# A change to a kernel

A Trainium2 kernel in raw Bass. Each change is traced through the code before it is run; then its result is given, and at the end why.

## The inputs

From the reference program:

~~~python
kernel_name = 'mk_xattn_ffn_d1_seqx_r4_a66b46'
~~~

The reference program's inputs, by name, type and shape:

~~~text
x: float32 [2, 1024, 256]
ctx_1024: float32 [2, 154, 256]
L0_xattn_proj_q: float32 [16, 256, 64]
L0_xattn_bias_q: float32 [1, 16, 1, 64]
L0_xattn_proj_k: float32 [16, 256, 64]
L0_xattn_bias_k: float32 [1, 16, 1, 64]
L0_xattn_proj_v: float32 [16, 256, 64]
L0_xattn_bias_v: float32 [1, 16, 1, 64]
L0_xattn_w_out: float32 [256, 1024]
L0_ffn_w_gate: float32 [704, 256]
L0_ffn_w_up: float32 [704, 256]
L0_ffn_w_down: float32 [256, 704]
~~~

## The kernel

This version passes the check below. Parts that the changes do not touch are left out, as marked.

~~~python
from contextlib import ExitStack
import numpy as np
import concourse.bass as bass
from concourse import mybir
ALU = mybir.AluOpType
ACT = mybir.ActivationFunctionType
AX = mybir.AxisListType
F32 = mybir.dt.float32
F16 = mybir.dt.float16
I32 = mybir.dt.int32
P = 128
B, N, D = 2, 1024, 256
L = 154
H, DK = 16, 64
F = 704
# ... lines 16 to 20 left out
KC = D // P
STEPS = N // P
PAIRS = H // 2
# ... lines 24 to 33 left out
HEADS_LAG = 5
PROJ_LAG = 10
HID_LAG = HEADS_LAG + 1
# ... lines 37 to 40 left out
GU = F // 2
# ... lines 42 to 48 left out
WS = 16.0
OUT = 1.0 / (WS * WS)
XS = 1.0 / DK ** 0.5
FS = 32.0
# ... lines 53 to 59 left out
def shift(i, s, d):
    return i + (s + d) // 2, (s + d) % 2
def peeled(i, n):
    return isinstance(i, int) and i == n
def last_tile(i, s):
    return peeled(i, STEPS - 1) and s == 1
def exists(i):
    return not isinstance(i, int) or 0 <= i < STEPS
def wait(eng, sem, value):
    if not isinstance(value, int) or value > 0:
        eng.wait_ge(sem, value)
# ... lines 71 to 75 left out
def xattn_ffn_kernel(nc, x, ctx_in, proj_q, bias_q, proj_k, bias_k, proj_v, bias_v, w_out,
                     w_gate, w_up, w_down, out):
    with ExitStack() as ctx:
        def sb(name, shape, dt):
            return ctx.enter_context(nc.sbuf_tensor(name, shape, dt))
        def sem(name):
            return ctx.enter_context(nc.semaphore(name))
# ... lines 83 to 90 left out
        q_odd = sb("q_odd", [P, 2, PAIRS, B * P], F16)
        bv = sb("bv", [1, H * DK], F32)
        wot_h = sb("wot_h", [P, PAIRS, D], F16)
        wot_l = sb("wot_l", [P, PAIRS, D], F16)
        wffn = sb("wffn", [P, WALL], F32)
        ident = sb("ident", [P, P], F32)
# ... lines 97 to 101 left out
        MEAN, RSTD, SHIFT = 8, 9, 10
        xnT_even = sb("xnT_even", [P, B, 2, KC, P], F16)
# ... lines 104 to 110 left out
        A2 = KC * W1 + 4 * D + F + FC * D + 2 * FP_ + 2 * FP_ + 2 * D
# ... lines 112 to 114 left out
        def halves(part, n):
            return (part.bitcast(F16)[:, j * n:(j + 1) * n] for j in range(2))
# ... lines 117 to 122 left out
        ctx_rows = a2[0:L // 2, ROWS0:ROWS0 + 2 * B * D].rearrange("p (j d) -> p j d", j=2 * B)
        assert ROWS0 + 2 * B * D <= A2
        bv_raw = arena[0:1, 4 * RAW - 4 * D:4 * RAW]
# ... lines 126 to 128 left out
        xsplit = arena[:, RAW + 512:RAW + 512 + 2 * D].bitcast(F16).rearrange("p (s a n) -> p s a n", s=2, a=2)
# ... lines 130 to 134 left out
        XN0 = 4 * RAW - 4 * D
        assert HID0 + 2 * QH <= XN0
        xnorm = arena[:, XN0:XN0 + 2 * D].rearrange("p (s n) -> p s n", s=2)
        xq = arena[:, XN0 + 2 * D:XN0 + 4 * D].rearrange("p (s n) -> p s n", s=2)
# ... lines 139 to 141 left out
        split = [part[:, k * TURN:(k + 1) * TURN].bitcast(F16)
                 for part in (a2[:, AT0:A2], arena[:, 4 * RAW:5 * RAW]) for k in range(2)]
        QT0 = 5 * RAW
        assert QT0 + 2 * WSLICE <= 6 * RAW
# ... lines 146 to 151 stand in the diff
            assert cursor[0] <= A2
            return a2[:, cursor[0] - n:cursor[0]]
        w1_h, w1_l = (take(KC * W1 // 2).bitcast(F16).rearrange("p (c n) -> p c n", c=KC) for _ in range(2))
        x_tmp = (take(2 * D), None, take(2 * D))
        silu = take(F)
        wdT = take(FC * D).bitcast(F16).rearrange("p (c n) -> p c n", c=FC)
        hq = take(2 * FP_).rearrange("p (s n) -> p s n", s=2)
        hT_h, hT_l = (take(FP_).bitcast(F16).rearrange("p (s n) -> p s n", s=2) for _ in range(2))
        y = take(2 * D).rearrange("p (s n) -> p s n", s=2)
# ... lines 161 to 165 left out
        hid = over(2 * F).rearrange("p (s n) -> p s n", s=2)
# ... lines 167 to 169 left out
        blk_x = sb("blk_x", [P, 4, 2 * D // BLOCK], F32)
        ps = ctx.enter_context(nc.psum_tensor("ps", [P, 8, 512], F32))
        PROJ_BANK = 6
        HT_BANK, D_BANK, XT_BANK = 4, 6, 7
        RING = 6
        ld_ctx, ld_k, ld_v, ld_o = sem("ld_ctx"), sem("ld_k"), sem("ld_v"), sem("ld_o")
        ld_x0, ld_x, ld_q, ld_ffn, ld_bias = sem("ld_x0"), sem("ld_x"), sem("ld_q"), sem("ld_ffn"), sem("ld_bias")
        ident_zero, ident_ready = sem("ident_zero"), sem("ident_ready")
        ones_ready, pad_zero = sem("ones_ready"), sem("pad_zero")
        bias_ready = sem("bias_ready")
        w_scaled, w_high, w_low = sem("w_scaled"), sem("w_high"), sem("w_low")
        job_mm, job_high, job_low = sem("job_mm"), sem("job_high"), sem("job_low")
        stats_done, ln_step = sem("stats_done"), sem("ln_step")
        task_mm, task_high, task_low = sem("task_mm"), sem("task_high"), sem("task_low")
        xn_ready, rows_hi, rows_lo, rows_done = sem("xn_ready"), sem("rows_hi"), sem("rows_lo"), sem("rows_done")
        scored, max_done = sem("scored"), sem("max_done")
        exp_done, rinv_ready = sem("exp_done"), sem("rinv_ready")
        p_high, p_low = sem("p_high"), sem("p_low")
        hid_high, hid_low = sem("hid_high"), sem("hid_low")
        turned = [sem("turned%d" % j) for j in range(QUADS)]
        proj_mm, proj_done = sem("proj_mm"), sem("proj_done")
        ctx_wide, v_zero = sem("ctx_wide"), sem("v_zero")
        bv_scaled, bv_high, bv_low, ld_bv = sem("bv_scaled"), sem("bv_high"), sem("bv_low"), sem("ld_bv")
        wscaled, wlowered, wvalued = sem("wscaled"), sem("wlowered"), sem("wvalued")
        wmagic, wsummed, wgrid, wq_done = sem("wmagic"), sem("wsummed"), sem("wgrid"), sem("wq_done")
# ... lines 195 to 201 stand in the diff
        hq_last = sem("hq_last")
        LAST_STEPS = 6
        ht_mm, ht_high, ht_low = sem("ht_mm"), sem("ht_high"), sem("ht_low")
        down_mm, y_ready = sem("down_mm"), sem("y_ready")
        stored = [sem("stored0"), sem("stored1")]
# ... lines 207 to 227 left out
        def query_tasks(i):
            return [("q", i, p) for p in range(0, PAIRS, pairs_of(i))]
# ... lines 230 to 233 left out
        def tasks_of(n):
            out = [t for i in range(1, STEPS) for t in query_tasks(i) if query_at(i, t[2]) == n]
# ... lines 236 to 240 left out
            out += [("xq", 0)] if n == 61 else []
            return out
        TASKS = [("x", 0)] + query_tasks(0)
        for n in range(SLOTS):
            TASKS += tasks_of(n)
        BODY = len(TASKS)
        TAIL = {0: [("h", 59), ("h", 60), ("w", W1_JOBS)], 1: [("h", 61), ("h", 62), ("w", W1_JOBS + 1)],
# ... lines 248 to 250 left out
        for n in sorted(TAIL):
            TASKS += TAIL[n]
        TASK_AT = {t: n for n, t in enumerate(TASKS)}
        HIGH_AT = {t: n for n, t in enumerate(t for t in TASKS if t[0] != "h")}
        def task_bank(n):
            if n == 0: return 7
            if n <= QUADS: return 6 + (n - 1) % 2
            return (4, 5, 7)[n % 3] if n < BODY else 4 + n % 2
        def user_before(n):
            before = [m for m in range(n) if task_bank(m) == task_bank(n)]
            return before[-1] if before else None
        def task_out(t):
            return ps[:, task_bank(TASK_AT[t]), :]
# ... lines 264 to 288 left out
        def heads_of(part, c):
            return part[:, c].rearrange("p (h k) -> p h k", h=H)
# ... lines 291 to 299 left out
        def queries(i):
            return q_odd[:, :] if i % 2 else q_even
        def rows_turned(i):
            return xnT_odd if i % 2 else xnT_even
        def part_of(j, part):
            return split[j][:, part * CHUNK:(part + 1) * CHUNK]
        def hid_part(n, part):
            return split[(n + HID_LAG) % QUADS][:, 2 * CHUNK + part * QH:2 * CHUNK + (part + 1) * QH]
        w_tiles = wffn[:, 0:W1T * D].rearrange("p (j d) -> p j d", j=W1T)
        wd_tiles = wffn[:, W1T * D:WALL].rearrange("p (r f) -> p r f", r=KC)
        block = ctx.enter_context(nc.Block())
        @block.sync
        def _(sp):
            sp.dma_start(ctx_rows, ctx_in.rearrange("b (s p) d -> p (b s) d", p=L // 2)).then_inc(ld_ctx, 16)
            for j, bias in enumerate((bias_q, bias_k)):
                sp.dma_start(bias_rows[j * PAIRS:(j + 1) * PAIRS, :],
                             bias.rearrange("o (a u) z k -> (o a) (u z k)", u=2)).then_inc(ld_bias, 16)
            def load_proj(name, w, s):
                sp.dma_start(raw[name].rearrange("p (h n) -> p h n", h=H),
                             w.rearrange("h (p c) k -> p h (c k)", c=KC)).then_inc(s, 16)
            load_proj("k", proj_k, ld_k)
            for v in range(2):
                sp.dma_start(xs[:, v, 0], x[0, rows_of(0, v)]).then_inc(ld_x0, 16)
            sp.dma_start(bv_raw, bias_v.rearrange("o h z k -> o (h z k)")).then_inc(ld_bv, 16)
            load_proj("q", proj_q, ld_q)
            for b in range(B):
                pairs = x[b].rearrange("(i v p) d -> v p i d", v=2, p=P)
                first = 1 if b == 0 else 0
                for v in range(2):
                    sp.dma_start(xs[:, v, b * STEPS // B + first:(b + 1) * STEPS // B], pairs[v, :, first:]).then_inc(ld_x, 16)
            load_proj("v", proj_v, ld_v)
            sp.dma_start(raw["o"].rearrange("p (r n) -> p r n", r=KC),
                         w_out.rearrange("(r p) n -> p r n", p=P)).then_inc(ld_o, 16)
            full, rest = F // P, F % P
            sp.dma_start(w_tiles[:, 0:full], w_gate[0:full * P, :].rearrange("(j p) d -> p j d", p=P)).then_inc(ld_ffn, 16)
            sp.dma_start(w_tiles[0:rest, full], w_gate[full * P:F, :]).then_inc(ld_ffn, 16)
            sp.dma_start(w_tiles[rest:P, full], w_up[0:P - rest, :]).then_inc(ld_ffn, 16)
            sp.dma_start(w_tiles[:, full + 1:], w_up[P - rest:F, :].rearrange("(j p) d -> p j d", p=P)).then_inc(ld_ffn, 16)
            sp.dma_start(wd_tiles, w_down.rearrange("(r p) f -> p r f", p=P)).then_inc(ld_ffn, 16)
            def turn(n):
                j, h = n % QUADS, n - HID_LAG
                if n < SLOTS: sp.wait_ge(p_low, n + 1)
                if h >= 0: sp.wait_ge(hid_low, h + 1)
                if n >= RING_P: sp.wait_ge(task_mm, TASK_AT[("h", n - RING_P)] + 1)
                if h >= RING_P: sp.wait_ge(proj_mm, h - RING_P + 1)
                at = slice(0 if n < SLOTS else 2 * CHUNKS, 2 * CHUNKS + (4 if h >= 0 else 0))
                sp.dma_start_transpose(pT[:, n % RING_P, at], split[j][:, at.start * P:at.stop * P]).then_inc(turned[j], 16)
            def turn_rows(i):
                sp.wait_ge(rows_lo, 2 * (i - 1))
                if i >= 2: sp.wait_ge(task_mm, TASK_AT[query_tasks(i - 2)[-1]] + 1)
                sp.dma_start_transpose(rows_turned(i).rearrange("p s a c n -> p (s a c) n"),
                                       xsplit.rearrange("p s a n -> p (s a n)")).then_inc(rows_done, 16)
            for n in range(SLOTS + HID_LAG):
                turn(n)
                for i in range(2, STEPS):
                    if rows_low_at(i, 1) == n + 1: turn_rows(i)
            def store(i):
# ... lines 357 to 363 stand in the diff
        @block.tensor
        def _(pe):
            def three(o, a_h, a_l, b_h, b_l, start, stop):
                pe.matmul(o, a_h, b_h, start=start, stop=False)
                pe.matmul(o, a_h, b_l, start=False, stop=False)
                return pe.matmul(o, a_l, b_h, start=False, stop=stop)
            def free(n):
                before = [m for m in range(n) if bank_of(m) == bank_of(n)]
                if before:
                    wait(pe, job_low, before[-1] + 1)
            pe.wait_ge(ident_ready, 1)
            pe.wait_ge(ld_bias, 32)
            pe.transpose(bank(J_BIAS)[:, 0:2 * PAIRS], bias_rows[:, :],
                         ident[0:2 * PAIRS, 0:2 * PAIRS]).then_inc(job_mm, 1)
            pe.wait_ge(ld_ctx, 16)
            rows = ctx_rows.rearrange("p j (d c) -> p j c d", c=KC)
            for c in range(KC):
                for j in range(2 * B):
                    last = pe.transpose(bank(J_CTX + c)[:, j * L // 2:(j + 1) * L // 2], rows[:, j, c],
                                        ident[0:L // 2, 0:L // 2])
# ... lines 384 to 386 left out
            for p in range(PAIRS):
                free(J_K + p)
                for c in range(KC):
                    last = three(bank(J_K + p)[:, 0:B * L], wk_h[:, c, p * P:(p + 1) * P],
# ... lines 391 to 393 left out
            def next_task(t):
                before = user_before(TASK_AT[t])
                if before is not None: pe.wait_ge(task_low, before + 1)
                return task_out(t)
            def turn_o(n):
# ... lines 399 to 401 left out
                for k in range(2):
                    for r in range(KC):
                        last = pe.transpose(o[:, (2 * k + r) * P:(2 * k + r + 1) * P],
                                            wo[:, r, (2 * n + k) * P:(2 * n + k + 1) * P], ident[:, :])
                last.then_inc(task_mm, 1)
            def values(b, n):
                o = next_task(("v", b, n))
                def fourth(part, a):
                    return part.rearrange("p (j r k) -> p r j k", r=4, k=DK)[:, a]
                for u, (chunk, a) in enumerate(parts_of_values(n)):
                    out_u = o[:, u * 256:(u + 1) * 256].rearrange("p (j k) -> p j k", k=DK)
                    keys = slice(chunk * P % LP, chunk * P % LP + P)
                    for c in range(KC):
                        three(out_u, cT_h[:, c, b, keys], cT_l[:, c, b, keys], fourth(wv_h[:, c], a), fourth(wv_l[:, c], a),
# ... lines 416 to 418 left out
                last.then_inc(task_mm, 1)
            def heads(n):
# ... lines 421 to 423 left out
                if i % (STEPS // B) == 0 and s == 0 and j == 0:
                    pe.wait_ge(task_low, TASK_AT[("v", b, 3)] + 1)
# ... lines 426 to 435 left out
                last.then_inc(task_mm, 1)
            def project(n):
# ... lines 438 to 440 left out
                if n < QUADS: pe.wait_ge(task_low, TASK_AT[("wo", n)] + 1)
                if s == 0 and j == 0: wait(pe, proj_done, i)
# ... lines 443 to 450 left out
            def turn_x(i):
# ... lines 452 to 456 left out
                last.then_inc(task_mm, 1)
            def query(i, p0):
                if i < 2:
                    pe.wait_ge(task_low, TASK_AT[("x", i)] + 1)
# ... lines 461 to 464 left out
                for k in range(pairs_of(i)):
                    p = p0 + k
                    for c in range(KC):
                        last = three(o[:, k * 256:(k + 1) * 256], wq_h[:, c, p * P:(p + 1) * P], wq_l[:, c, p * P:(p + 1) * P],
                                     v[:, :, 0, c], v[:, :, 1, c], c == 0, c == KC - 1)
                last.then_inc(task_mm, 1)
            def score(m):
                i, s, j = place(m)
                if s == 0:
                    pe.wait_ge(task_low, TASK_AT[("q", i, 2 * j + 2 - pairs_of(i))] + 1)
                wait(pe, exp_done, m - 1)
                q_h, q_l = (queries(i)[:, part] for part in range(2))
                for k in range(2):
                    p = 2 * j + k
                    for n, (q, kt) in enumerate(((q_h, kT_h), (q_h, kT_l), (q_l, kT_h))):
                        for u in range(2):
                            r = slice(u * DK, (u + 1) * DK)
                            last = pe.matmul(ps[:, 2 * (j % 2) + u, k * L:(k + 1) * L], q[r, p, s * P:(s + 1) * P],
                                             kt[r, batch(i), p], start=n == 0, stop=n == 2)
                last.then_inc(scored, 1)
            def turn_xq_first():
                pe.wait_ge(xq_done, 1)
                o = next_task(("xq", 0))
                for s in range(B):
                    for c in range(KC):
                        last = pe.transpose(o[:, (2 * s + c) * P:(2 * s + c + 1) * P], xq[:, s, c * P:(c + 1) * P], ident[:, :])
                last.then_inc(task_mm, 1)
            def turn_weights(n):
# ... lines 493 to 495 left out
                if kind == "w1":
                    for k in range(min(4, W1T - j0)):
                        last = pe.transpose(o[:, k * P:(k + 1) * P], w_tiles[:, j0 + k, c * P:(c + 1) * P], ident[:, :])
                else:
                    for k in range(2):
                        m = min(P, F - (j0 + k) * P)
                        for r in range(KC):
                            last = pe.transpose(o[0:m, k * D + r * P:k * D + (r + 1) * P],
                                                wd_tiles[:, r, (j0 + k) * P:(j0 + k) * P + m], ident[:, :])
                last.then_inc(task_mm, 1)
            def task(t):
# ... lines 507 to 511 left out
                if t[0] == "xq": turn_xq_first()
# ... lines 513 to 521 left out
            for t in query_tasks(0):
                query(0, t[2])
            pe.wait_ge(job_low, J_END)
            for n in range(SLOTS):
                score(n)
# ... lines 527 to 543 stand in the diff
                    pe.wait_ge(task_low, TASK_AT[("xq", 0)] + 1)
# ... lines 545 to 551 stand in the diff
            def turn_h(i, s):
                t = 2 * i + s
                if last_tile(i, s):
                    pe.wait_ge(hq_last, LAST_STEPS)
                else:
                    pe.wait_ge(hq_done, t + 1)
                if t == 0: pe.wait_ge(pad2_zero, 2)
                if ht_bank(i, s) == HT_BANK:
                    wait(pe, ht_low, t - 2 if last_tile(i, s) else t)
                else:
                    pe.wait_ge(hid_ready, 2 * STEPS)
                for c in range(FC):
                    last = pe.transpose(ps[:, ht_bank(i, s) + c // 4, (c % 4) * P:(c % 4 + 1) * P],
                                        hq[:, s, c * P:(c + 1) * P], ident[:, :])
                last.then_inc(ht_mm, 1)
            def down(i, s):
# ... lines 568 to 570 left out
                wait(pe, y_ready, t)
                pe.matmul(ps[:, D_BANK, 0:D], ident_y[:, :], xs[:, s, i], start=True, stop=False)
                for c in range(FC):
                    last = three(ps[:, D_BANK, 0:D], hT_h[:, s, c * P:(c + 1) * P], hT_l[:, s, c * P:(c + 1) * P],
                                 wdT[:, c, 0:D], wdT[:, c, D:2 * D], False, c == FC - 1)
                last.then_inc(down_mm, 1)
            def ffn(i):
# ... lines 578 to 584 stand in the diff
                        project(n)
                    if (i, s) == (1, 1): pe.wait_ge(task_low, len(TASKS))
                    if (i, s) == (2, 0): pe.wait_ge(proj_done, STEPS)
                    if exists(summed[0]): down(*summed)
                    if exists(turned[0]): turn_h(*turned)
# ... lines 590 to 599 left out
        def _(act):
            def split_part(name, high, scale, c):
                act.activation(heads_of(high, c), by_chunk(name)[:, c], ACT.Copy, scale=scale).then_inc(w_high, 1)
            def split_proj(name, high, scale):
                for c in range(KC):
                    split_part(name, high, scale, c)
            for c in range(KC):
                act.wait_ge(job_mm, J_CTX + c + 1)
                act.activation(cT_h[:, c, :, 0:L], bank(J_CTX + c)[:, 0:B * L].rearrange("p (b n) -> p b n", b=B),
                               ACT.Copy).then_inc(job_high, 1)
# ... lines 610 to 612 left out
            act.activation(bv_raw, bv_raw, ACT.Copy, scale=WS).then_inc(bv_scaled, 1)
            act.wait_ge(bv_scaled, 1)
            act.activation(bv_h, bv_raw, ACT.Copy).then_inc(bv_high, 1)
# ... lines 616 to 625 left out
            def x_high(i):
                act.activation(rows_turned(i)[:, :, 0].rearrange("p s c n -> p s (c n)"),
                               task_out(("x", i)).rearrange("p (s n) -> p s n", s=B), ACT.Copy).then_inc(task_high, 1)
            def o_high(t):
                o = task_out(t)
                if t[0] == "wo":
                    n = t[1]
                    act.activation(wot_h[:, 2 * n:2 * n + 2].rearrange("p a d -> p (a d)"), o, ACT.Copy,
                                   scale=WS).then_inc(task_high, 1)
                else:
                    act.wait_ge(v_zero, 2 + sum(len(rows_of_part(*t)) for t in PARTS))
                    for u, (c, a) in enumerate(parts_of_values(t[2])):
                        for at in rows_of_part(c, a):
                            last = act.activation(v_h[at, t[1], :, PARTS.index((c, a)), 0:DK],
                                                  o[at, u * 256:(u + 1) * 256].rearrange("p (j k) -> p j k", k=DK), ACT.Copy)
                    last.then_inc(task_high, 1)
            def q_high(i, p0):
                o = task_out(("q", i, p0))
# ... lines 644 to 646 left out
                last.then_inc(task_high, 1)
            def weights_high(n):
                kind, c, j0 = WT_JOBS[n]
                o = task_out(("w", n))
                if kind == "w1":
                    w = min(4, W1T - j0) * P
                    last = act.activation(w1_h[:, c, j0 * P:j0 * P + w], o[:, 0:w], ACT.Copy, scale=-FS)
                else:
                    act.wait_ge(pad2_zero, 1)
                    for k in range(2):
                        m = min(P, F - (j0 + k) * P)
                        last = act.activation(wdT[0:m, j0 + k, 0:D], o[0:m, k * D:(k + 1) * D], ACT.Copy, scale=-FS)
                last.then_inc(task_high, 1)
            def high(t):
                if t[0] == "h": return
                act.wait_ge(task_mm, TASK_AT[t] + 1)
                if t[0] == "x": x_high(t[1])
                elif t[0] == "q": q_high(t[1], t[2])
# ... lines 665 to 671 stand in the diff
                i, s, j = place(n)
                act.wait_ge(max_done, n + 1)
                wait(act, p_low, n - 3)
                for k in range(4):
                    h = 4 * j + k
                    last = act.activation(prob[:, j, k * LP:k * LP + L],
                                          ps[:, 2 * (j % 2) + k % 2, (k // 2) * L:(k // 2 + 1) * L],
                                          ACT.Exp, bias=negmax[:, s, h:h + 1])
                last.then_inc(exp_done, 1)
            def high_p(n):
                j = n % QUADS
                act.wait_ge(exp_done, n + 1)
                wait(act, turned[j], 16 * (n // QUADS))
                act.activation(part_of(j, 0), prob[:, j], ACT.Copy).then_inc(p_high, 1)
            def high_hid(n):
                m = n + HID_LAG
                act.wait_ge(task_low, TASK_AT[("h", n)] + 1)
                wait(act, turned[m % QUADS], 16 * (m // QUADS))
                act.activation(hid_part(n, 0), hidden_f[:, n % 2], ACT.Copy).then_inc(hid_high, 1)
            def magnitude_h(i, s):
                v, _, m = h_tmp[s]
                act.wait_ge(hvalued, 2 * i + s + 1)
                act.activation(m, v, ACT.Abs, scale=GRID).then_inc(hmagic, 1)
            def magnitude_x(i):
                v, _, m = x_tmp
                act.wait_ge(xvalued, i + 1)
                act.activation(m, v, ACT.Abs, scale=GRID).then_inc(xmagic, 1)
            def normalised(dst, i, done):
                for s in range(B):
                    last = act.activation(dst[:, s], xs[:, s, i], ACT.Identity,
                                          bias=ln[:, SHIFT, bass.ds(s * STEPS + i, 1)],
                                          scale=ln[:, RSTD, bass.ds(s * STEPS + i, 1)])
                last.then_inc(done, 1)
            def rows_normal(i):
                if i >= 3: act.wait_ge(rows_lo, 2 * (i - 2))
                if i == 2: act.wait_ge(task_mm, TASK_AT[("x", 1)] + 1)
                for s in range(B):
                    last = act.activation(xn[:, s].rearrange("p (c d) -> p d c", c=KC),
                                          xs[:, s, i].rearrange("p (d c) -> p d c", c=KC), ACT.Identity,
                                          bias=ln[:, SHIFT, s * STEPS + i:s * STEPS + i + 1],
                                          scale=ln[:, RSTD, s * STEPS + i:s * STEPS + i + 1])
                last.then_inc(xn_ready, 1)
            def rows_high(i):
                act.wait_ge(xn_ready, i + 1)
                if i >= 3: act.wait_ge(rows_done, 16 * (i - 2))
                act.activation(xsplit[:, :, 0], xn, ACT.Copy).then_inc(rows_hi, 1)
# ... lines 718 to 727 stand in the diff
                if n >= HEADS_LAG + 2: high_hid(n - HEADS_LAG - 2)
                for t in tasks_of(n):
                    if t[0] == "q": high(t)
                exps(n)
# ... lines 732 to 739 left out
                if m == 4 and 0 < i <= W_STEPS:
                    act.wait_ge(wvalued, 2 * i)
                    act.activation(wtmp[1], wtmp[0], ACT.Abs, scale=GRID).then_inc(wmagic, 1)
# ... lines 743 to 752 left out
            for t in query_tasks(0)[1:]:
# ... lines 754 to 757 left out
                slot(n)
            high_p(SLOTS - 1)
            high_hid(HID_BODY)
            high_hid(HID_BODY + 1)
# ... lines 762 to 768 stand in the diff
                               ACT.Copy, scale=-HS).then_inc(ht_high, 1)
            def y_copy(i, s):
                act.wait_ge(down_mm, 2 * i + s + 1)
                wait(act, stored[s], 16 * i)
                act.activation(y[:, s], ps[:, D_BANK, 0:D], ACT.Copy, scale=1.0 / (HS * FS)).then_inc(y_ready, 1)
            def ffn(i):
                for s in range(B):
# ... lines 776 to 782 stand in the diff
                        if t[0] == "h": high_hid(t[1])
                    if exists(shift(i, s, -1)[0]): magnitude_h(*shift(i, s, -1))
                    if exists(turned[0]): h_high(*turned)
                    if exists(summed[0]): y_copy(*summed)
                    if peeled(i, LATE - 3) and s == 1: act.wait_ge(ln_step, 2 * LN_ROWS + 2 * LN_STEPS)
                    if s == 1 and exists(i + 2): magnitude_x(i + 2)
# ... lines 789 to 801 left out
        def _(dve):
            dve.wait_ge(job_mm, J_BIAS + 1)
            for n, scale in enumerate((XS, 1.0)):
                last = dve.tensor_scalar(biasT[:, n * PAIRS:(n + 1) * PAIRS], bank(J_BIAS)[:, n * PAIRS:(n + 1) * PAIRS],
                                         scale, None, ALU.mult)
            last.then_inc(bias_ready, 1)
            dve.wait_ge(bias_ready, 1)
            dve.tensor_scalar(ln[:, 7, 0:1], biasT[:, 0:1], 1.0, None, ALU.mult).then_inc(job_low, 1)
            for c in range(KC):
                dve.wait_ge(job_high, c + 1)
                dve.tensor_tensor(cT_l[:, c, :, 0:L], bank(J_CTX + c)[:, 0:B * L].rearrange("p (b n) -> p b n", b=B),
                                  cT_h[:, c, :, 0:L], ALU.subtract).then_inc(job_low, 1)
            dve.wait_ge(ld_k, 16)
            for c in range(KC):
                dve.wait_ge(w_high, c + 1)
                last = dve.scalar_tensor_tensor(heads_of(wk_l, c), by_chunk("k")[:, c], 1.0, heads_of(wk_h, c),
                                                ALU.mult, ALU.subtract)
# ... lines 819 to 822 left out
            def layernorm(t0, t1, base, parts=range(2 + NEWTON)):
# ... lines 824 to 831 left out
                if 0 in parts:
                    done(dve.tensor_tensor(r[0], st[:, 1], st[:, 4], ALU.add), False)
                    done(dve.tensor_tensor(r[1], st[:, 1], st[:, 4], ALU.subtract), False)
                    done(dve.tensor_tensor(r[2], st[:, 2], st[:, 5], ALU.add))
                    done(dve.tensor_scalar(r[MEAN], r[0], 0.5, None, ALU.mult), False)
                    done(dve.scalar_tensor_tensor(r[3], r[1], 0.25, r[1], ALU.mult, ALU.mult), False)
                    done(dve.tensor_scalar(r[4], r[2], 1.0 / D, EPS, ALU.mult, ALU.add))
                    done(dve.tensor_tensor(r[5], r[4], r[3], ALU.add))
                if 1 in parts:
                    done(dve.tensor_scalar(r[6].bitcast(I32), r[5].bitcast(I32), 1, None, ALU.logical_shift_right))
                    done(dve.tensor_scalar(r[RSTD].bitcast(I32), r[6].bitcast(I32), -1.0, float(0x5F375A00), ALU.mult, ALU.add))
# ... lines 843 to 851 left out
            def o_low(t):
                o = task_out(t)
                if t[0] == "wo":
                    n = t[1]
                    dve.scalar_tensor_tensor(wot_l[:, 2 * n:2 * n + 2].rearrange("p a d -> p (a d)"), o, WS,
                                             wot_h[:, 2 * n:2 * n + 2].rearrange("p a d -> p (a d)"),
                                             ALU.mult, ALU.subtract).then_inc(task_low, 1)
                else:
# ... lines 860 to 865 left out
                    last.then_inc(task_low, 1)
# ... lines 867 to 879 left out
            def scale_proj(name, ld):
                dve.wait_ge(ld, 16)
                dve.tensor_scalar(raw[name], raw[name], WS, None, ALU.mult).then_inc(w_scaled, 1)
            for p in range(PAIRS):
                dve.wait_ge(job_high, J_K + p)
                dve.scalar_tensor_tensor(kT_l[:, :, p], bank(J_K + p)[:, 0:B * L].rearrange("p (b n) -> p b n", b=B),
                                         biasT[:, PAIRS + p:PAIRS + p + 1], kT_h[:, :, p], ALU.add,
                                         ALU.subtract).then_inc(job_low, 1)
            def q_low(i, p0):
                o = task_out(("q", i, p0))
                for k in range(pairs_of(i)):
                    p = p0 + k
                    last = dve.scalar_tensor_tensor(queries(i)[:, 1, p], o[:, k * 256:(k + 1) * 256], biasT[:, p:p + 1],
                                                    queries(i)[:, 0, p], ALU.add, ALU.subtract)
                last.then_inc(task_low, 1)
            def row_max(n):
                i, s, j = place(n)
                dve.wait_ge(scored, n + 1)
                v = ps[:, 2 * (j % 2):2 * (j % 2) + 2, 0:PW].rearrange("p u (k n) -> p u k n", k=2)
                dve.tensor_reduce(negmax[:, s, 4 * j:4 * j + 4].rearrange("p (k u) -> p u k", k=2), v, AX.X, ALU.max,
                                  negate=True).then_inc(max_done, 1)
            def per_head(n):
                return task_out(("h", n))[:, 0:4 * HB].rearrange("p (r k) -> p r k", r=4)
            def inverse(n):
                dve.wait_ge(task_mm, TASK_AT[("h", n)] + 1)
                dve.reciprocal(rinv[:, n % 2].unsqueeze(2), per_head(n)[:, :, DK:DK + 1]).then_inc(rinv_ready, 1)
            def scale_hid(n):
                dve.wait_ge(rinv_ready, n + 1)
                wait(dve, hid_low, n - 1)
                dve.tensor_tensor(hidden_f[:, n % 2].rearrange("p (r k) -> p r k", r=4), per_head(n)[:, :, 0:DK],
                                  rinv[:, n % 2].unsqueeze(2).to_broadcast([P, 4, DK]), ALU.mult).then_inc(task_low, 1)
            def add_attention(i):
                dve.wait_ge(proj_mm, 8 * (i + 1))
                xv = xs[:, :, i]
                dve.scalar_tensor_tensor(xv, ps[:, PROJ_BANK, :].rearrange("p (s d) -> p s d", s=2), OUT, xv,
                                         ALU.mult, ALU.add).then_inc(proj_done, 1)
# ... lines 916 to 918 left out
            def block_scales(src, r, done, t):
                amax, scale, inv = r
                dve.tensor_reduce(amax, blocks(src), AX.X, ALU.max, apply_absolute_value=True).then_inc(done, 1)
                dve.wait_ge(done, 3 * t + 1)
                dve.tensor_scalar(scale, amax, SIXTH, 1e-12, ALU.mult, ALU.max).then_inc(done, 1)
                dve.wait_ge(done, 3 * t + 2)
                dve.reciprocal(inv, scale).then_inc(done, 1)
            def weights_low(n):
                kind, c, j0 = WT_JOBS[n]
                o = task_out(("w", n))
                if kind == "w1":
                    w = min(4, W1T - j0) * P
                    last = dve.scalar_tensor_tensor(w1_l[:, c, j0 * P:j0 * P + w], o[:, 0:w], -FS,
                                                    w1_h[:, c, j0 * P:j0 * P + w], ALU.mult, ALU.subtract)
                else:
                    for k in range(2):
                        m = min(P, F - (j0 + k) * P)
                        last = dve.scalar_tensor_tensor(wdT[0:m, j0 + k, D:2 * D], o[0:m, k * D:(k + 1) * D], -FS,
                                                        wdT[0:m, j0 + k, 0:D], ALU.mult, ALU.subtract)
                last.then_inc(task_low, 1)
            def x_low(i):
                h, l = (rows_turned(i)[:, :, part].rearrange("p s c n -> p s (c n)") for part in range(2))
                dve.tensor_tensor(l, task_out(("x", i)).rearrange("p (s n) -> p s n", s=B), h, ALU.subtract).then_inc(task_low, 1)
            def low(t):
                if t[0] == "h":
                    scale_hid(t[1])
                    return
                dve.wait_ge(task_high, HIGH_AT[t] + 1)
                if t[0] == "x": x_low(t[1])
                elif t[0] == "q": q_low(t[1], t[2])
# ... lines 949 to 956 stand in the diff
                dve.wait_ge(xnormed, i + 1)
                block_scales(both(xnorm), [blk_x[:, r] for r in range(3)], xscaled, i)
            def minus_grid(tmp, summed, done, t):
                v, _, m = tmp
                dve.scalar_tensor_tensor(v, m, 1.5 * GRID, v, ALU.max, ALU.add).then_inc(summed, 1)
                dve.wait_ge(summed, t + 1)
                dve.scalar_tensor_tensor(v, m, 1.5 * GRID, v, ALU.max, ALU.subtract).then_inc(done, 1)
# ... lines 964 to 973 stand in the diff
                    dve.wait_ge(wmagic, w + 1)
                    dve.scalar_tensor_tensor(v, m, 1.5 * GRID, v, ALU.max, ALU.add).then_inc(wsummed, 1)
                else:
                    dve.wait_ge(wsummed, w + 1)
                    dve.scalar_tensor_tensor(v, m, 1.5 * GRID, v, ALU.max, ALU.subtract).then_inc(wgrid, 1)
            def slot(n):
# ... lines 980 to 991 left out
                if w is not None:
                    if m == 1:
                        if w == 0: dve.wait_ge(ld_ffn, 80)
                        wait(dve, wq_done, 2 * w)
# ... lines 996 to 1023 left out
            for t in query_tasks(0)[0:2]:
# ... lines 1025 to 1027 left out
            for t in query_tasks(0)[2:]:
                low(t)
            for n in range(SLOTS):
                slot(n)
            inverse(SLOTS - 1 - HEADS_LAG)
            for t in tasks_of(SLOTS - 1):
                low(t)
# ... lines 1035 to 1041 stand in the diff
                wait(dve, hq_done, t - 1)
                dve.wait_ge(hid_ready, t + 1)
                block_scales(hid[:, s], [blk_h[:, s, r] for r in range(3)], hscaled, t)
            def grid_h(i, s):
                dve.wait_ge(hmagic, 2 * i + s + 1)
                minus_grid(h_tmp[s], hsummed, hgrid, 2 * i + s)
            def quantise_last(i, s):
# ... lines 1049 to 1055 left out
                then(dve.tensor_tensor(blocks(v), blocks(hid[:, s]), spread(blk_h[:, s, 2]), ALU.mult), 1)
                then(dve.tensor_scalar(e.bitcast(I32), v.bitcast(I32), 0x7F800000, None, ALU.bitwise_and), 2)
                then(dve.tensor_scalar(m, e, 1.0, MAGIC, ALU.max, ALU.mult), 3)
                then(dve.scalar_tensor_tensor(e, v, BELOW, m, ALU.mult, ALU.add), 4)
                dve.wait_ge(ht_mm, t - 1)
                then(dve.tensor_tensor(e, m, e, ALU.subtract), 5)
                then(dve.tensor_tensor(blocks(hq[:, s, 0:F]), blocks(e), spread(blk_h[:, s, 1]), ALU.mult), LAST_STEPS)
            def h_low(i, s):
                dve.wait_ge(ht_high, 2 * i + s + 1)
                dve.scalar_tensor_tensor(hT_l[:, s], ht_banks(i, s), -HS, hT_h[:, s], ALU.mult, ALU.subtract).then_inc(ht_low, 1)
            def ffn(i):
                for s in range(B):
                    if s == 0 and exists(i + 1): grid_x(i + 1)
# ... lines 1069 to 1075 stand in the diff
                    scales_h(i, s)
                    if (i, s) == (0, 0): add_attention(STEPS - 2)
                    if (i, s) == (LATE - 3, 0):
                        dve.wait_ge(stats_done, 4 * STEPS)
                        layernorm(EARLY, STEPS, 2 * LN_ROWS + LN_STEPS, [0, 1])
                    if (i, s) == (LATE - 3, 1): layernorm(EARLY, STEPS, 2 * LN_ROWS + LN_STEPS, [2, 3, 4])
                    if last_tile(i, s): h_low(*shift(i, s, -TURN_LAG))
                    if exists(shift(i, s, -1)[0]): grid_h(*shift(i, s, -1))
                    if last_tile(i, s):
                        h_low(*shift(i, s, -2))
                    elif exists(shift(i, s, -TURN_LAG)[0]):
                        h_low(*shift(i, s, -TURN_LAG))
# ... lines 1088 to 1093 left out
        def _(pool):
            pool.memset(below[:, :], BELOW)
            pool.memset(ident[:, :], 0.0).then_inc(ident_zero, 1)
            pool.wait_ge(ident_zero, 1)
            pool.affine_select(out=ident[:, :], in_=ident[:, :], compare_op=ALU.not_equal, fill=1.0, base=0,
# ... lines 1099 to 1101 left out
            pool.affine_select(out=ident_y[:, :], in_=ident_y[:, :], compare_op=ALU.not_equal, fill=HS * FS, base=0,
# ... lines 1103 to 1122 left out
            pool.tensor_tensor(bv_l, bv_raw, bv_h, ALU.subtract).then_inc(bv_low, 1)
            for n, name, high, low in ((1, "q", wq_h, wq_l), (2, "v", wv_h, wv_l)):
                for c in range(KC):
                    pool.wait_ge(w_high, KC * n + c + 1)
                    last = pool.tensor_tensor(heads_of(low, c), by_chunk(name)[:, c], heads_of(high, c), ALU.subtract)
                last.then_inc(w_low, 1)
            def low_p(n):
                j = n % QUADS
                pool.wait_ge(p_high, n + 1)
                pool.tensor_tensor(part_of(j, 1), prob[:, j], part_of(j, 0), ALU.subtract).then_inc(p_low, 1)
            def low_hid(n):
                pool.wait_ge(hid_high, n + 1)
                pool.tensor_tensor(hid_part(n, 1), hidden_f[:, n % 2], hid_part(n, 0), ALU.subtract).then_inc(hid_low, 1)
            def rows_low(i, s):
                pool.wait_ge(rows_hi, i - 1)
                pool.tensor_tensor(xsplit[:, s, 1], xn[:, s], xsplit[:, s, 0], ALU.subtract).then_inc(rows_lo, 1)
# ... lines 1139 to 1144 left out
            def weights_value(w, half):
                if half == 0:
                    pool.wait_ge(wscaled, 3 * w + 3)
                    pool.tensor_tensor(blk_w[:, 3], blk_w[:, 2], below[:, :].to_broadcast([P, WSLICE // BLOCK]),
                                       ALU.mult).then_inc(wlowered, 1)
                    pool.wait_ge(wlowered, w + 1)
                pool.tensor_tensor(blocks(weights_part(wtmp[0], half)), blocks(weights_slice(w, half)),
                                   spread(weights_part(blk_w[:, 3], half)), ALU.mult).then_inc(wvalued, 1)
            def weights_round(w, half):
                pool.wait_ge(wgrid, w + 1)
                pool.tensor_tensor(blocks(weights_slice(w, half)), blocks(weights_part(wtmp[0], half)),
                                   spread(weights_part(blk_w[:, 1], half)), ALU.mult).then_inc(wq_done, 1)
            def value(v, src, r, scaled, lowered, valued, t):
                pool.wait_ge(scaled, 3 * t + 3)
                pool.tensor_tensor(r[3], r[2], below[:, :].to_broadcast([P, r[2].shape[1]]), ALU.mult).then_inc(lowered, 1)
                pool.wait_ge(lowered, t + 1)
                pool.tensor_tensor(blocks(v), blocks(src), spread(r[3]), ALU.mult).then_inc(valued, 1)
            def value_x(i):
# ... lines 1163 to 1169 stand in the diff
                i, m = divmod(n, 8)
                w = i - 1 if 0 < i <= W_STEPS else None
                if n >= 1: low_p(n - 1)
                if n >= HEADS_LAG + 2: low_hid(n - HEADS_LAG - 2)
# ... lines 1174 to 1176 left out
                if n == 20:
                    pool.wait_ge(task_mm, TASK_AT[VALUES[-1]] + 1)
# ... lines 1179 to 1185 left out
                if n == 59: round_x(0)
                if n == 62: value_x(1)
            for n in range(SLOTS):
                slot(n)
# ... lines 1190 to 1195 stand in the diff
            def round_h(i, s):
                t = 2 * i + s
                wait(pool, ht_mm, t - 1)
                pool.wait_ge(hgrid, t + 1)
                pool.tensor_tensor(blocks(hq[:, s, 0:F]), blocks(h_tmp[s][0]), spread(blk_h[:, s, 1]), ALU.mult).then_inc(hq_done, 1)
            def ffn(i):
                for s in range(B):
                    if s == 0 and exists(i + 1): round_x(i + 1)
# ... lines 1204 to 1209 stand in the diff
                            pool.wait_ge(turned[j], 32 * STEPS)
                        pool.memset(hq[:, :, F:FP_], 0.0).then_inc(pad2_zero, 1)
                    if exists(shift(i, s, -1)[0]): round_h(*shift(i, s, -1))
            steps(pool, ffn, first=2, last=STEPS - 2)
_INS = ['x', 'ctx_1024', 'L0_xattn_proj_q', 'L0_xattn_bias_q', 'L0_xattn_proj_k', 'L0_xattn_bias_k',
        'L0_xattn_proj_v', 'L0_xattn_bias_v', 'L0_xattn_w_out', 'L0_ffn_w_gate', 'L0_ffn_w_up', 'L0_ffn_w_down']
def kernel(**inputs):
# ... lines 1217 to 1226 left out
    args.append(nc.dram_tensor("out_dram", (B, N, D), _mybir.dt.float32, kind="ExternalOutput").ap())
# ... lines 1228 to 1230 left out
~~~

## The check

Each version is built for the chip and then run in the instruction-level simulator with its race detector on. The run must end, and the outputs must be finite and agree with the reference within bounds. A version can fail by a data race, a semaphore race, a deadlock, NaN or inf, wrong values, a read of memory that it has not written, or a refusal by the build. The simulator fills memory that was never written with NaN and refuses most reads of bytes that still belong to an earlier tile.

## Change 1, to the kernel above

~~~diff
--- before.py
+++ after.py
@@ -146,6 +146,7 @@
         xn = arena[:, QT0 + 2 * WSLICE:QT0 + 2 * WSLICE + 2 * D].rearrange("p (s d) -> p s d", s=2)
         assert QT0 + 2 * WSLICE + 2 * D <= 6 * RAW
         wtmp = [arena[:, QT0 + j * WSLICE:QT0 + (j + 1) * WSLICE] for j in range(2)]
+        xqsplit = q_odd.rearrange("p h a t -> p (h a t)")[:, 0:8 * D].rearrange("p (k s a n) -> p k s a n", k=2, s=2, a=2)
         cursor = [0]
         def take(n):
             cursor[0] += n
@@ -195,7 +196,7 @@
         pad2_zero = sem("pad2_zero")
         xnormed, xscaled, xvalued, xlowered = sem("xnormed"), sem("xscaled"), sem("xvalued"), sem("xlowered")
         xmagic, xsummed, xgrid, xq_done = sem("xmagic"), sem("xsummed"), sem("xgrid"), sem("xq_done")
-        xqt_mm, xqt_high, xqt_low = sem("xqt_mm"), sem("xqt_high"), sem("xqt_low")
+        xq_hi, xq_lo, xq_turned = sem("xq_hi"), sem("xq_lo"), sem("xq_turned")
         gu_mm, silu_done, hid_ready = sem("gu_mm"), sem("silu_done"), sem("hid_ready")
         hscaled, hlowered, hvalued = sem("hscaled"), sem("hlowered"), sem("hvalued")
         hmagic, hsummed, hgrid, hq_done = sem("hmagic"), sem("hsummed"), sem("hgrid"), sem("hq_done")
@@ -357,7 +358,18 @@
                 for s in range(B):
                     wait(sp, y_ready, 2 * i + s + 1)
                     sp.dma_start(out[batch(i), rows_of(i, s), :], y[:, s, :]).then_inc(stored[s], 16)
+            def turn_xq(i):
+                sp.wait_ge(xq_lo, i)
+                if i == 1:
+                    sp.wait_ge(task_mm, TASK_AT[query_tasks(STEPS - 1)[-1]] + 1)
+                else:
+                    sp.wait_ge(gu_mm, 2 * i - 2)
+                sp.dma_start_transpose(rows_turned(i).rearrange("p s a c n -> p (s a c) n"),
+                                       xqsplit[:, i % 2].rearrange("p s a n -> p (s a n)")).then_inc(xq_turned, 16)
+            turn_xq(1)
+            turn_xq(2)
             for i in range(STEPS):
+                if i + 3 < STEPS: turn_xq(i + 3)
                 store(i)
             for s in range(B):
                 sp.wait_ge(stored[s], 16 * STEPS)
@@ -527,17 +539,10 @@
                 for t in tasks_of(n):
                     task(t)
                 if n >= PROJ_LAG: project(n - PROJ_LAG)
-            def turn_xq(i, s):
-                t = 2 * i + s
-                pe.wait_ge(xq_done, i + 1)
-                wait(pe, xqt_low, t - 2)
-                if t == 2: pe.wait_ge(task_low, max(n for n in range(BODY) if task_bank(n) == XT_BANK) + 1)
-                for c in range(KC):
-                    last = pe.transpose(ps[:, XT_BANK, c * P:(c + 1) * P], xq[:, s, c * P:(c + 1) * P], ident[:, :])
-                last.then_inc(xqt_mm, 1)
             def gate_up(i, s):
                 t = 2 * i + s
-                if t >= 2: pe.wait_ge(xqt_low, t - 1)
+                v = rows_turned(i)
+                if t >= 2: pe.wait_ge(xq_turned, 16 * i)
                 if t == 0:
                     pe.wait_ge(exp_done, SLOTS)
                     pe.wait_ge(task_low, TASK_AT[("w", W1_JOBS - 1)] + 1)
@@ -545,7 +550,7 @@
                 wait(pe, hid_ready, t)
                 for m in range(4):
                     for c in range(KC):
-                        last = three(ps[:, m, 0:GU], xnT_even[:, s, 0, c], xnT_even[:, s, 1, c],
+                        last = three(ps[:, m, 0:GU], v[:, s, 0, c], v[:, s, 1, c],
                                      w1_h[:, c, m * GU:(m + 1) * GU], w1_l[:, c, m * GU:(m + 1) * GU],
                                      c == 0, c == KC - 1)
                 last.then_inc(gu_mm, 1)
@@ -578,7 +583,6 @@
                 for s in range(B):
                     turned, summed = shift(i, s, -TURN_LAG), shift(i, s, -DOWN_LAG)
                     gate_up(i, s)
-                    if not (peeled(i, 0) and s == 0) and exists(shift(i, s, 1)[0]): turn_xq(*shift(i, s, 1))
                     for t in tail_of(2 * i + s):
                         task(t)
                     for n in PROJ_TAIL.get(2 * i + s, ()):
@@ -665,7 +669,7 @@
                 elif t[0] == "w": weights_high(t[1])
                 elif t[0] == "xq":
                     act.activation(xnT_even[:, :, 0].rearrange("p s c n -> p s (c n)"),
-                                   task_out(t).rearrange("p (s n) -> p s n", s=B), ACT.Copy, scale=-1.0).then_inc(task_high, 1)
+                                   task_out(t).rearrange("p (s n) -> p s n", s=B), ACT.Copy).then_inc(task_high, 1)
                 else: o_high(t)
             high(("x", 0))
             def exps(n):
@@ -718,10 +722,10 @@
             def normal_x(i):
                 wait(act, xvalued, i)
                 normalised(xnorm, i, xnormed)
-            def xq_high(i, s):
-                act.wait_ge(xqt_mm, 2 * i + s - 1)
-                act.activation(xnT_even[:, s, 0].rearrange("p c t -> p (c t)"), ps[:, XT_BANK, 0:D], ACT.Copy,
-                               scale=-1.0).then_inc(xqt_high, 1)
+            def xq_high(i):
+                act.wait_ge(xq_done, i + 1)
+                wait(act, xq_turned, 16 * (i - 2))
+                act.activation(xqsplit[:, i % 2, :, 0], xq, ACT.Copy).then_inc(xq_hi, 1)
             def slot(n):
                 i, m = divmod(n, 8)
                 if n >= 1: high_p(n - 1)
@@ -762,7 +766,7 @@
             def silu_gate(i, s):
                 act.wait_ge(gu_mm, 2 * i + s + 1)
                 act.activation(silu.rearrange("p (m n) -> p m n", m=2), ps[:, 0:2, 0:GU], ACT.Silu,
-                               scale=1.0 / FS).then_inc(silu_done, 1)
+                               scale=-1.0 / FS).then_inc(silu_done, 1)
             def h_high(i, s):
                 act.wait_ge(ht_mm, 2 * i + s + 1)
                 act.activation(hT_h[:, s], ht_banks(i, s),
@@ -776,7 +780,7 @@
                     turned, summed = shift(i, s, -TURN_LAG), shift(i, s, -DOWN_LAG)
                     silu_gate(i, s)
                     if s == 0 and exists(i + 2): normal_x(i + 2)
-                    if not (peeled(i, 0) and s == 0) and exists(shift(i, s, 1)[0]): xq_high(*shift(i, s, 1))
+                    if s == 0 and exists(i + 1): xq_high(i + 1)
                     for t in tail_of(2 * i + s):
                         high(t)
                     for t in tail_of(2 * i + s):
@@ -949,8 +953,7 @@
                 elif t[0] == "w": weights_low(t[1])
                 elif t[0] == "xq":
                     h, l = (xnT_even[:, :, part].rearrange("p s c n -> p s (c n)") for part in range(2))
-                    dve.scalar_tensor_tensor(l, task_out(t).rearrange("p (s n) -> p s n", s=B), -1.0, h,
-                                             ALU.mult, ALU.subtract).then_inc(task_low, 1)
+                    dve.tensor_tensor(l, task_out(t).rearrange("p (s n) -> p s n", s=B), h, ALU.subtract).then_inc(task_low, 1)
                 else: o_low(t)
             def scales_x(i):
                 wait(dve, xq_done, i)
@@ -964,10 +967,6 @@
             def grid_x(i):
                 dve.wait_ge(xmagic, i + 1)
                 minus_grid(x_tmp, xsummed, xgrid, i)
-            def xq_low(i, s):
-                dve.wait_ge(xqt_high, 2 * i + s - 1)
-                h, l = (xnT_even[:, s, part].rearrange("p c t -> p (c t)") for part in range(2))
-                dve.scalar_tensor_tensor(l, ps[:, XT_BANK, 0:D], -1.0, h, ALU.mult, ALU.subtract).then_inc(xqt_low, 1)
             def minus_grid_w(w, half):
                 v, m = wtmp
                 if half == 0:
@@ -1035,7 +1034,7 @@
             def hidden(i, s):
                 t = 2 * i + s
                 dve.wait_ge(silu_done, t + 1)
-                dve.scalar_tensor_tensor(hid[:, s].rearrange("p (m n) -> p m n", m=2), ps[:, 2:4, 0:GU], 1.0 / FS,
+                dve.scalar_tensor_tensor(hid[:, s].rearrange("p (m n) -> p m n", m=2), ps[:, 2:4, 0:GU], -1.0 / FS,
                                          silu.rearrange("p (m n) -> p m n", m=2), ALU.mult, ALU.mult).then_inc(hid_ready, 1)
             def scales_h(i, s):
                 t = 2 * i + s
@@ -1069,7 +1068,6 @@
                     if s == 1 and exists(i + 2): scales_x(i + 2)
                     if (i, s) == (0, 0): dve.wait_ge(p_low, SLOTS)
                     hidden(i, s)
-                    if not (peeled(i, 0) and s == 0) and exists(shift(i, s, 1)[0]): xq_low(*shift(i, s, 1))
                     for t in tail_of(2 * i + s):
                         if t[0] == "h": inverse(t[1])
                         low(t)
@@ -1163,7 +1161,6 @@
                 value(x_tmp[0], both(xnorm), [blk_x[:, r] for r in range(4)], xscaled, xlowered, xvalued, i)
             def round_x(i):
                 if i == 1: pool.wait_ge(task_mm, TASK_AT[("xq", 0)] + 1)
-                wait(pool, xqt_mm, 2 * i - 2)
                 pool.wait_ge(xgrid, i + 1)
                 pool.tensor_tensor(blocks(both(xq)), blocks(x_tmp[0]), spread(blk_x[:, 1]), ALU.mult).then_inc(xq_done, 1)
             def slot(n):
@@ -1190,6 +1187,9 @@
             low_p(SLOTS - 1)
             low_hid(HID_BODY)
             low_hid(HID_BODY + 1)
+            def xq_low(i):
+                pool.wait_ge(xq_hi, i)
+                pool.tensor_tensor(xqsplit[:, i % 2, :, 1], xq, xqsplit[:, i % 2, :, 0], ALU.subtract).then_inc(xq_lo, 1)
             def value_h(i, s):
                 t = 2 * i + s
                 value(h_tmp[s][0], hid[:, s], [blk_h[:, s, r] for r in range(4)], hscaled, hlowered, hvalued, t)
@@ -1204,6 +1204,7 @@
                     for t in tail_of(2 * i + s):
                         if t[0] == "h": low_hid(t[1])
                     if s == 1 and exists(i + 2): value_x(i + 2)
+                    if s == 0 and exists(i + 1): xq_low(i + 1)
                     if not last_tile(i, s): value_h(i, s)
                     if (i, s) == (0, 0):
                         for j in range(QUADS):
~~~

### Trace

1. The diff in order:
- `xqsplit` is a new F16 view of `q_odd`, elements 0:2048, as k=2, s=2, a=2, n=256.
- `xqt_*` semaphores go; `xq_hi`, `xq_lo`, `xq_turned` come.
- SP gains `turn_xq(i)`: waits on `xq_lo`, `task_mm` or `gu_mm`, then a DMA transpose into `rows_turned(i)`. `turn_xq(1)`, `turn_xq(2)` come before the store loop, `turn_xq(i + 3)` before `store(i)`.
- PE loses `turn_xq(i, s)` (bank 7). `gate_up` waits `xq_turned, 16 * i` and reads `rows_turned(i)`.
- ACT: the "xq" task and `silu_gate` change sign; `xq_high(i)` fills part 0 of `xqsplit`.
- DVE: "xq" low part becomes a plain subtract; `xq_low` goes; `hidden` scales by `-1.0 / FS`.
- Pool: `round_x` loses its `xqt_mm` wait; `xq_low(i)` fills part 1 and increments `xq_lo`.

2. Does the view fit and is it free? `q_odd` holds 2·8·256 = 4096 F16 per partition; the view uses 2·2·2·256 = 2048, exactly the high part, which the queries of i = 7 use. The first write, ACT `xq_high(1)`, follows `silu_gate(0, 0)`, which waits for `gu_mm` 1. `gate_up(0, 0)` has `pe.wait_ge(exp_done, SLOTS)`, so every score that read `q_odd` is finished. That closes the overlay.

3. Signs. `minus_grid` ends with max(m, ...) minus the sum, so `xq` is the negated grid value. Before, both copies multiplied by -1; now `xnT` stays negative, gate and up come out negated, and `scale=-1.0 / FS` in `silu_gate` and `-1.0 / FS` in `hidden` restore both. Tile 0, through the "xq" task, is unnegated too. The values agree.

4. Layout of the transpose. The input columns are (s a n), 1024 of them, giving 8 blocks of 128; the output is (s a c) n. With n = c·128 + d, block (s, a, c) is what the old PE transpose of `xq[:, s, c * P:(c + 1) * P]` produced. F16 into SBUF from SP suits the DMA transpose rules. The `rearrange` call on a tensor handle has the printed precedent `rows_turned(i).rearrange`.

5. Overwriting `xq`. With `wait(pool, xqt_mm, 2 * i - 2)` gone, what keeps `round_x(i)` off readers of `xq` for i-1? ACT's read ends before `xq_hi`, on which Pool `xq_low(i - 1)` waits; that instruction comes before `round_x(i)` in Pool's order. Pool's own read of `xq` in `xq_low(i - 1)` is covered through the waits: Pool's later `value_x(i)` raises `xvalued`, ACT's `magnitude_x(i)` waits for it, DVE's `grid_x(i)` waits for `xmagic`, and `round_x(i)` waits for `xgrid` i + 1. For i = 1 the printed `task_mm` wait on ("xq", 0) covers the PE read.

6. Reuse of the two halves and the destination. `xq_high(3)` waits `xq_turned` 16, so half 1 has been read by `turn_xq(1)`. `turn_xq(2)` writes `xnT_even` after `gu_mm` 2, that is after both tiles of `gate_up(0)`. `turn_xq(3)` writes `xnT_odd` after `gu_mm` 4. `turn_xq(1)` writes `xnT_odd` after the last query of step 7. All are covered.

7. Can two transposes share `xq_turned` in flight? `xq_high(i + 1)` follows `silu_gate(i, 0)`, which needs `gate_up(i, 0)`, which needs `xq_turned` 16·i. So `turn_xq(i + 1)` issues only after `turn_xq(i)` has landed: the counts cannot mix. All transposes come from SP, one stream.

8. SP executes in order; what stands before `turn_xq(1)`? The loop `for n in range(SLOTS + HID_LAG): turn(n)` with SLOTS = 64 (8 per step) and HID_LAG = 6, so n runs to 69. For n = 69, h = 63 and `sp.wait_ge(hid_low, 64)` must pass before `turn_xq(1)` can be issued.

9. Where does increment 64 of `hid_low` come from? From Pool `low_hid(63)`, after `high_hid(63)` on ACT, which waits for `task_low` of ("h", 63), which needs PE `heads(63)`. In the body, the last inverse is `inverse(SLOTS - 1 - HEADS_LAG)` = 58. After it only the tail creates "h" tasks: `TAIL = {0: [("h", 59), ("h", 60), ...], 1: [("h", 61), ("h", 62), ...],`. Both printed lists are closed without 63. The remaining entries are left out, but ("h", 63) must exist, since SP waits for it and the earlier version ends, so its natural place is a key of 2 or more.

10. Where does PE run key 2? `ffn(i)` on PE does `gate_up(i, s)` first, then `for t in tail_of(2 * i + s): task(t)`. Key 2 is tile (1, 0), after `gate_up(1, 0)`. There t = 2, so `if t >= 2: pe.wait_ge(xq_turned, 16 * i)` asks for 16. The cycle is:
- PE stops in `gate_up(1, 0)` for `xq_turned` 16;
- only SP `turn_xq(1)` can raise it;
- SP stands at `turn(69)` waiting for `hid_low` 64;
- that needs `heads(63)`, behind `gate_up(1, 0)` on PE.
Before, `gate_up(1, 0)` waited for `xqt_low` 1, fed by PE, ACT and DVE with no SP in the path, so SP could lag.

11. Could another line break it? `turn_xq(1)` is called after `store` is defined, after the whole turn loop; no other instruction increments `xq_turned`. `pe.wait_ge(task_low, len(TASKS))` at tile (1, 1) fits tail tasks running through tile 2. A key of 3 would deadlock equally. `turn(69)` also needs `proj_mm` 64 - RING_P, whose projections may lie in later tiles; RING_P and PROJ_TAIL are left out.

12. Store order. `turn_xq(3)` before `store(0)`: `xq_high(3)` in `ffn(2)` needs `y_copy` no further than tile 3 - DOWN_LAG, and only tile 2 onward waits on `stored`. DOWN_LAG is left out; with a lag of 2 or more no `y_copy` that waits on `stored` stands ahead of `xq_high(3)`.

13. `rows_turned(i)` tests `i % 2`; the definition of `steps` is left out, and whether i is a number inside it is not shown. If it is not, the build might refuse or the wrong buffer be chosen; this rests on unseen lines.

14. Weighing: data, signs, overlay and counts hold. The SP order does not: `turn_xq(1)` sits behind a turn that needs a PE task placed after the `gate_up` that needs `turn_xq(1)`. The cycle holds on every schedule, given the tail's place for ("h", 63). The forecast is a deadlock.

Verdict before the run: it deadlocks (chance of passing: 8 in 100).

### Result

The version deadlocked.

~~~text
DeadlockException: Deadlock detected!
simulate(): machine quiescent with 20 timeline(s) still parked — deadlock:
  core 0 I-3645: parked on SemWait { wait: SyncWait { sync_type: semaphore, id: 167, ant_name: Some("xq_turned"), wait_mode: sem_ge_imm, wait_value: Some(16), wait_reg: None }, receive_overhead_ns: 12 }
  core 0 I-403: parked on SemWait { wait: SyncWait { sync_type: semaphore, id: 136, ant_name: Some("hid_low"), wait_mode: sem_ge_imm, wait_value: Some(64), wait_reg: None }, receive_overhead_ns: 0 }
  core 0 I-5585: parked on SemWait { wait: SyncWait { sync_type: semaphore, id: 168, ant_name: Some("gu_mm"), wait_mode: sem_ge_imm, wait_value: Some(3), wait_reg: None }, receive_overhead_ns: 8 }
  core 0 I-6697: parked on SemWait { wait: SyncWait { sync_type: semaphore, id: 169, ant_name: Some("silu_done"), wait_mode: sem_ge_imm, wait_value: Some(3), wait_reg: None }, receive_overhead_ns: 7 }
  core 0 I-7450: parked on SemWait { wait: SyncWait { sync_type: semaphore, id: 135, ant_name: Some("hid_high"), wait_mode: sem_ge_imm, wait_value: Some(64), wait_reg: None }, receive_overhead_ns: 35 }
[cut]
~~~

## Trying a fix

Steps 8 to 10 found this cycle: PE parks at `xq_turned` 16, SP in `turn(69)` at `hid_low` 64, Pool in `low_hid(63)` at `hid_high` 64. ACT's `gu_mm` 3 and DVE's `silu_done` 3 follow. `turn_xq(1)` must precede `turn(69)`; the message is cut.

~~~diff
--- before.py
+++ after.py
@@ -351,12 +351,4 @@
                 sp.dma_start_transpose(rows_turned(i).rearrange("p s a c n -> p (s a c) n"),
                                        xsplit.rearrange("p s a n -> p (s a n)")).then_inc(rows_done, 16)
-            for n in range(SLOTS + HID_LAG):
-                turn(n)
-                for i in range(2, STEPS):
-                    if rows_low_at(i, 1) == n + 1: turn_rows(i)
-            def store(i):
-                for s in range(B):
-                    wait(sp, y_ready, 2 * i + s + 1)
-                    sp.dma_start(out[batch(i), rows_of(i, s), :], y[:, s, :]).then_inc(stored[s], 16)
             def turn_xq(i):
                 sp.wait_ge(xq_lo, i)
@@ -367,5 +359,13 @@
                 sp.dma_start_transpose(rows_turned(i).rearrange("p s a c n -> p (s a c) n"),
                                        xqsplit[:, i % 2].rearrange("p s a n -> p (s a n)")).then_inc(xq_turned, 16)
-            turn_xq(1)
+            for n in range(SLOTS + HID_LAG):
+                if n == SLOTS + HID_LAG - 1: turn_xq(1)
+                turn(n)
+                for i in range(2, STEPS):
+                    if rows_low_at(i, 1) == n + 1: turn_rows(i)
+            def store(i):
+                for s in range(B):
+                    wait(sp, y_ready, 2 * i + s + 1)
+                    sp.dma_start(out[batch(i), rows_of(i, s), :], y[:, s, :]).then_inc(stored[s], 16)
             turn_xq(2)
             for i in range(STEPS):
~~~

SP had already issued `turn(68)` while PE was parked, and Pool passes `xq_low(1)` before `low_hid(63)`, so `turn_xq(1)` can be issued there and frees `gate_up(1, 0)`. `turn(69)` then needs only the work of tile (1, 0), likely also for its `proj_mm` count. The main risk is hidden behind the deadlock: if `steps` passes an `i` that is no Python number, `rows_turned(i)` may pick one buffer for every step and give wrong values. Chance of passing: 50 in 100.

The patched version passed the check.

The run confirms the move: `turn_xq(1)` in front of `turn(69)` cures the ring, and the values agree, so the forecast's fear of one buffer for every step did not come true; no chip run was made. `turn(69)` gains no order, since ("h", 63) already follows `gate_up(1, 0)`. Nothing is given up. "must precede" holds for PE's present order: running ("h", 63) ahead of that `gate_up` might be another place to mend, if the `proj_mm` count of `turn(69)` is also reached by then; it was not run. The `proj_mm` remark guessed at left-out lines.

## Why change 1 failed

The deciding rule comes from the code: each engine's stream meets its waits in order, so a ring of such waits never opens. Before the change `gate_up(1, 0)` waited for `xqt_low`, fed by PE, ACT and DVE, and SP stood outside the path.

A chip would hang too: the Trainium skill's page on debugging hangs names an unsatisfiable set of semaphore waits as a usual cause (not run).

The trace in hindsight. The forecast was right. Step 10 decided it, on the SP order found in steps 8 and 9.

Steps 9 and 10 placed ("h", 63) at key 2 although the rest of `TAIL` is left out. The result supports key 2: under key 3 Pool would first have met `xq_low(2)`, whose `xq_hi` 2 ACT had not given.

Step 11's RING_P, step 12's DOWN_LAG and step 13's type of `i` rested on left-out lines. The patched version keeps `rows_turned(i)` and `turn_xq(i + 3)` before `store(i)` and passes, so neither the build refusal nor the wrong buffer that step 13 feared occurs, and the store order does no harm.

To carry over. When work moves onto an in-order queue such as SP's, list every wait already ahead of the new instruction on that queue, and check that none of them needs work that any engine reaches only after a wait, direct or through other engines, for the new instruction.
